# Transformer layers ending in a top-4 mixture of sixteen experts

A Trainium2 kernel in raw Bass, and a series of changes to it. Each change is traced through the code, then its result is given.

Each compute engine walks its own instruction stream, first over the shared list `prog` and then over the routed expert tiles, and only explicit semaphores order the streams. In the expert part the tensor engine transposes a tile of rows (banks 0 and 1), multiplies by the gate and up weights (banks 4 and 5), transposes the activated product (banks 2 and 3) and applies the down weights (banks 6 and 7). ACT copies the transposes out of PSUM and applies `Silu`, while the vector engine forms the product in `mul` and scales the result rows by `wts` in `y_copy`. Tiles alternate between two halves of each tile buffer, with steps 0 to 3 written out and a `Fori` loop after them. The slot tokens in `idrow` are transposed once near the start and copied into `ids` and `wts`, and `s_ids` announces them.

## The inputs

The reference program's inputs, by name, type and shape:

~~~text
x: float32 [16, 64, 512]
ctx_4096: float32 [16, 64, 512]
L0_ffn_U1: float32 [512, 128]
L0_ffn_V1: float32 [128, 2752]
L0_ffn_U2: float32 [1376, 128]
L0_ffn_V2: float32 [128, 512]
L0_ffn_b1: float32 [2752]
L0_ffn_b2: float32 [512]
L1_xattn_Wq: float32 [1536, 512]
L1_xattn_Wk: float32 [384, 512]
L1_xattn_Wv: float32 [384, 512]
L1_xattn_Wo: float32 [512, 1536]
L1_ffn_gate_w: float32 [16, 512]
L1_ffn_bias: float32 [16]
L1_ffn_Wg: float32 [16, 256, 512]
L1_ffn_Wu: float32 [16, 256, 512]
L1_ffn_Wd: float32 [16, 512, 256]
L1_ffn_Sg: float32 [256, 512]
L1_ffn_Su: float32 [256, 512]
L1_ffn_Sd: float32 [512, 256]
~~~

## The kernel

This version passes the check below. Parts that the changes do not touch are left out, as marked.

~~~python
from contextlib import ExitStack
import concourse.bass as bass
from concourse import mybir
F32 = mybir.dt.float32
I32 = mybir.dt.int32
U32 = mybir.dt.uint32
ALU = mybir.AluOpType
ACT = mybir.ActivationFunctionType
AX_X = mybir.AxisListType.X
P = 128
B, S, D = 16, 64, 512
T = B * S
J = T // P
KC = D // P
DH = 8
RANK, INTER = 128, 1376
NF = -(-INTER // P)
LASTF = INTER - (NF - 1) * P
G, HG, HD = 4, 4, 96
NQT = G * 3
E, I, TOPK = 16, 256, 4
EW = (KC + I // P) * D
COLS = (48, 48, 48, 48, E, E)
COL0 = (0, 48, 96, 144, 192, 208)
TW = 224
TILES = T * TOPK // P + E - 1
RING = 4
EARLY = 4
EPS = 1e-5
SCALE = float(HD) ** -0.5
def build(nc, x_d, ctx_d, ctxT_d, cst_d, u1_d, v1_d, u2_d, v2_d, b1_d, b2_d,
          wq_d, wk_d, wv_d, wo_d, gw_d, gb_d, we_d, ws_d, free_d, out_d):
    slot_d = nc.dram_tensor("slot_rows", ((P + 1) * P, D), F32, kind="Internal").ap()
    blocks_d = slot_d.rearrange("(c p) d -> c p d", p=P)
    id_d = nc.dram_tensor("slots", (P, 2 * P), F32, kind="Internal").ap()
    with ExitStack() as stack:
        def sb(name, shape, dt=F32):
            return stack.enter_context(nc.sbuf_tensor(name, shape, dt))
        def sem(name):
            return stack.enter_context(nc.semaphore(name))
# ... lines 41 to 48 left out
        zrow = sb("zrow", [P, 2, D])
        ident, blk8, tri, ones = (cst[:, i * P:(i + 1) * P] for i in range(4))
        c0 = 4 * P
        iota16 = cst[:, c0:c0 + 16]
# ... lines 53 to 135 left out
        ringi = sb("ringi", [P, E], I32)
        idrow = sb("idrow", [P, P, 2])
        ids = sb("ids", [P, P + 1], I32)
        wts = sb("wts", [P, P + 1])
        sidx = sb("sidx", [P, 2], I32)
        blank = rq[:, 7168:8192]
        ps = stack.enter_context(nc.psum_tensor("ps", [P, 8, 512], F32))
# ... lines 143 to 206 left out
        s_tab = sem("tables_done")
        s_idl = sem("slot_tokens_loaded")
        s_idt = sem("slot_tokens_transposed")
        s_ids = sem("slot_tokens_ready")
        s_hg = sem("shared_gate_up_done")
        s_hraw = sem("shared_gate_up_kept")
# ... lines 213 to 225 left out
        s_esil = sem("expert_silu_done")
        s_ez = sem("expert_act_done")
        s_tz = sem("act_transposed")
        s_tzc = sem("act_copied")
# ... lines 230 to 243 left out
        def unit():
            return ("kv", fill.pop(0))
# ... lines 246 to 267 left out
        for h in range(2):
            beside = {0: [(1, 6), (1, 7)], 1: [(2, j) for j in range(4)]}[h]
            for c in range(NF):
                prog.append(("f_gu", h, c))
                if h == 1 and c < 2:
                    prog += [("f_out", j) for j in ((1, 2), (3,))[c]]
                if c:
                    prog.append(("f_z", h, c - 1))
                i = c // 2
                if c % 2 == 0 and i < len(beside):
                    if beside[i] != (1, 6):
                        prog.append(("ln_stat", *beside[i]))
                if c % 2 == 1 and i < len(beside):
                    prog.append(("ln_z", *beside[i]))
                if c % 2 == 0 and 1 <= i <= len(beside):
                    prog.append(("ln_t", *beside[i - 1]))
            prog += [("f_z", h, NF - 1), ("f_oz", h)]
# ... lines 285 to 300 left out
        NU = 2 * B
        tail_of = ((10, 1, "ln_z"), (11, 2, "ln_t"), (12, 1, "gate"), (13, 1, "place"))
        WAY = [((7, 0, "op0"), (9, 0, "op1"), (9, 1, "ln_stat")) + tail_of,
# ... lines 304 to 306 left out
        def way(n, place):
            here = [(what, 3, j) if what[:3] == "ln_" else (what, j)
                    for j in range(J) for off, at, what in WAY[(j >= 4) + (j >= 5)] if at == place and n == 4 * j + off]
            prog.extend(sorted(here, key=lambda step: step[0] != "ln_z"))
        BESIDE = {25: (0,), 28: (1,), 29: (2,)}
        since = len(prog)
        for n in range(NU + 1):
# ... lines 314 to 321 left out
            q, r = n // 8, n % 8
            if q < 3 and r % 2 == 0:
                prog.append(("q", q + 1, r // 2))
            way(n, 0)
# ... lines 326 to 338 left out
        def order(kinds):
            return {step: i for i, step in enumerate(p for p in prog if p[0] in kinds)}
        TRN = order(("a_t", "ln_t", "t", "gate", "place", "count"))
        KVN = order(("kv",))
        LNN = order(("ln_z",))
        STN = order(("a_stat", "ln_stat"))
        block = stack.enter_context(nc.Block())
        def halves(unit):
            return slice(S * unit[-1], S * unit[-1] + S)
        def shared_down(j):
            return ps[:, (6 if j < J - 2 else 4) + j % 2, :]
# ... lines 350 to 422 left out
        def _(pool):
            def link(ins, n=[0]):
                n[0] += 1
                ins.then_inc(chain_p, 1)
                pool.wait_ge(chain_p, n[0])
# ... lines 428 to 433 left out
            def root(col):
                stats[0] += 1
                pool.wait_ge(s_stat, stats[0])
                link(pool.tensor_scalar(ve[:, col:col + 1], mv[:, col, 1:2], EPS, None, ALU.add))
                pool.tensor_tensor(rstd[:, col:col + 1], ve[:, col:col + 1], half[:, :], ALU.pow).then_inc(s_rstd, 1)
            def place_ids(j):
                for k in range(TOPK):
                    if j:
                        pool.wait_ge(s_sc[k], 16 * j)
                    pool.indirect_dma_start(
                        out=id_d.rearrange("a (b c) -> (a b) c", c=2),
                        out_offset=bass.IndirectOffsetOnAxis(ap=sloti[:, j, k:k + 1], axis=0),
                        in_=tokw[:, j, k, :], in_offset=None).then_inc(s_sc[k], 16)
            for step in prog:
# ... lines 448 to 453 left out
                elif step[0] == "ln_stat":
                    root(J * step[1] + step[2])
                    if step[1] == 3 and step[2] >= J - 2:
                        place_ids(step[2] - 2)
                elif step[0] == "ln_z" and step[1] == 1:
                    j = step[2]
                    if j == 0:
# ... lines 461 to 480 left out
            for k in range(TOPK):
                pool.wait_ge(s_sc[k], 16 * J)
            pool.dma_start(idrow[:, :, :].rearrange("p a c -> p (a c)"), id_d).then_inc(s_idl, 16)
            pool.wait_ge(s_tabl, 1)
            pool.wait_ge(s_tab, 1)
            pool.wait_ge(s_ids, 1)
            pool.wait_ge(s_free, 1)
            pool.wait_ge(s_pad, 16)
            pool.wait_ge(s_out, 16 * J)
            def add_rows(i, par, before):
                col = pool.value_load(tab[0:1, bass.ds(i, 1)], min_val=0, max_val=P)
                if not isinstance(i, int) or i >= 2:
                    pool.wait_ge(s_ys[par], i * 8 if par == 0 else i * 8 - 8)
                pool.tensor_copy(sidx[:, par:par + 1], ids[:, bass.ds(col, 1)]).then_inc(s_si, 1)
                if before is not None:
                    pool.wait_ge(s_ys[1 - par], before)
# ... lines 497 to 502 left out
            def rows_before(i):
                return pool.value_load(tab[0:1, bass.ds(i + COL0[3], 1)], min_val=16, max_val=8 * TILES + 16)
# ... lines 505 to 515 left out
        def _(act):
# ... lines 517 to 523 left out
            def copied(step, dst):
                n = TRN[step]
                act.wait_ge(s_tr, n + 1)
                act.copy(dst, ps[:, n % 2, :] if len(dst.shape) == 2 else
                         ps[:, n % 2, :].rearrange("p (k t) -> p k t", k=KC)).then_inc(s_trc, 1)
            def out_rows(j):
                act.wait_ge(s_x4, j + 1)
                act.dma_start(out_d[j * P:(j + 1) * P, :], xr[:, j, :]).then_inc(s_out, 16)
            for step in prog:
# ... lines 533 to 556 left out
                elif kind == "kv":
# ... lines 558 to 561 left out
                    if unit[0] == "k":
                        _, t, h, _ = unit
                        bs = slice(8 * h, 8 * h + 8)
                        act.copy(kT[0:HD, t, bs, halves(unit)],
                                 bank[0:HD, :].rearrange("p (b s) -> p b s", b=8))
                        act.copy(kT[32 * t:32 * t + 32, 3, bs, halves(unit)],
                                 bank[HD:P, :].rearrange("p (b s) -> p b s", b=8)).then_inc(s_prc, 1)
                    else:
                        j = unit[1]
                        act.copy(v[halves(unit), 2 * j, :], bank[0:S, 0:G * HD])
                        act.copy(v[halves(unit), 2 * j + 1, :], bank[S:P, 0:G * HD]).then_inc(s_prc, 1)
                elif kind == "f_in":
                    h = step[1]
                    act.wait_ge(s_pt, h + 1)
                    act.copy(pT, ps[:, 7, :]).then_inc(s_ptc, 1)
                elif kind == "f_gu":
                    _, h, c = step
# ... lines 579 to 587 left out
                elif kind == "f_oz":
                    act.wait_ge(s_oz, step[1] + 1)
                    act.copy(oz, ps[:, 6, :]).then_inc(s_ozc, 1)
                elif kind == "q":
                    _, q, g = step
                    if q == 1 and g == 0:
                        act.wait_ge(s_fill, 5 * 16)
                    act.wait_ge(s_q, 4 * q + g + 1)
                    act.copy(qT[0:HD, q % 2, :, 4 * g:4 * g + 3, :].rearrange("p b h s -> p h b s"),
                             ps[0:HD, 4:6, :].rearrange("p a b -> p (a b)")[:, 0:768]
                             .rearrange("p (h b s) -> p h b s", h=3, b=4)).then_inc(s_qca, 1)
# ... lines 599 to 620 left out
                elif kind in ("place", "count"):
                    n = TRN[step]
                    act.wait_ge(s_tr, n + 1)
                    if kind == "count":
                        act.copy(nE, ps[:, n % 2, 0:E]).then_inc(s_trc, 1)
                    else:
                        if step[1]:
                            act.wait_ge(s_sl, step[1])
                        act.copy(pos[:, :], ps[:, n % 2, 0:E]).then_inc(s_trc, 1)
                elif kind == "sh_gu":
                    j = step[1]
                    act.wait_ge(s_hg, j + 1)
                    if j < EARLY:
                        act.copy(graw[:, j, :], ps[:, 4 + j % 2, :]).then_inc(s_hraw, 1)
                    else:
                        act.wait_ge(s_hz, j - 1)
                        act.activation(sg[:, j % 2, :], ps[:, 4 + j % 2, 0:I], ACT.Silu).then_inc(s_hsil, 1)
                elif kind == "sh_silu":
                    j = step[1]
                    act.wait_ge(s_hraw, j + 1)
                    if j >= 2:
                        act.wait_ge(s_hz, j - 1)
                    act.activation(sg[:, j % 2, :], graw[:, j, 0:I], ACT.Silu).then_inc(s_hsil, 1)
                elif kind == "sh_t":
                    j = step[1]
                    act.wait_ge(s_ht, j + 1)
                    act.copy(zgT[:, j % 2, :], ps[:, 2 + j % 2, 0:I]).then_inc(s_htc, 1)
                elif kind == "tables":
                    act.wait_ge(s_tabt, 1)
                    act.copy(tab[:, :], ps[0:1, 1, 0:TW]).then_inc(s_tab, 1)
                elif kind == "sh_d" and step[1] >= 3:
                    out_rows(step[1] - 3)
            def x_copy(i, par):
                act.wait_ge(s_tx, i + 1)
                act.copy(xT[:, par, :], ps[:, par, :]).then_inc(s_txc, 1)
            def z_copy(i, par):
                act.wait_ge(s_tz, i + 1)
                act.copy(zgT[:, par, :], ps[:, 2 + par, 0:I]).then_inc(s_tzc, 1)
            def silu(i, par):
                act.wait_ge(s_eg, i + 1)
                act.activation(sg[:, par, :], ps[:, 4 + par, 0:I], ACT.Silu).then_inc(s_esil, 1)
            def x_load(i, par):
                block_of = act.value_load(tab[0:1, bass.ds(i, 1)], min_val=0, max_val=P)
                act.wait_ge(s_tx, i - 1)
                act.dma_start(xrow[:, par, :], blocks_d[bass.ds(block_of, 1), :, :].rearrange("a p d -> (a p) d"))\
                    .then_inc(s_gx[par], 16)
            x_copy(0, 0)
            act.wait_ge(s_tabl, 1)
            act.wait_ge(s_tab, 1)
            tail = act.value_load(head[0:1, 4:5], min_val=28, max_val=TILES - 3)
            def act_step(i, par, more=True):
                x_copy(i + 1, 1 - par)
                if not isinstance(i, int) or i:
                    z_copy(i - 1, 1 - par)
                if more:
                    x_load(i + 3, 1 - par)
                silu(i, par)
            x_load(2, 0)
            act_step(0, 0)
            act.wait_ge(s_idt, 1)
            act.copy(ids[:, 0:P], ps[:, 7, 0:P])
            act.copy(wts[:, 0:P], ps[:, 7, P:2 * P]).then_inc(s_ids, 1)
            for i in range(1, 4):
                act_step(i, i % 2)
            with act.Fori(4, tail, 2) as n:
                act_step(n, 0)
                act_step(n + 1, 1)
            act_step(tail, 0)
            act_step(tail + 1, 1, more=False)
            act_step(tail + 2, 0, more=False)
            z_copy(tail + 2, 0)
            silu(tail + 3, 1)
            z_copy(tail + 3, 1)
        @block.vector
        def _(dve):
            count = [0]
            def link(ins):
                count[0] += 1
                ins.then_inc(chain_v, 1)
                dve.wait_ge(chain_v, count[0])
            def probs(n):
                dve.wait_ge(s_p, n + 1)
                link(dve.reciprocal(srs[:, n % 4, :], ssum[:, n % 4, :]))
                dve.tensor_tensor(prob[:, n % 2, :, :], prob[:, n % 2, :, :],
                                  srs[:, n % 4, :].rearrange("p (u a) -> p u a", a=1).to_broadcast((P, 4, P)),
                                  ALU.mult).then_inc(s_pn, 1)
            def pick(row, j, to):
                link(dve.tensor_tensor(ohs[:, :, :], onehot[:, j, :, :],
                                       row.rearrange("p (a e) -> p a e", a=1).to_broadcast((P, TOPK, E)), ALU.mult))
                link(dve.tensor_reduce(to, ohs[:, :, :], AX_X, ALU.add))
            nt, used, endT, startT, ordi, ordx, skip, one, tmp = (tb[:, i, :] for i in range(1, 10))
            hit = tt[:, 0:E]
            ue = tt[:, E:2 * E]
            eu = tt[:, 2 * E:3 * E]
            def chosen(to, row, op, key, values):
                link(dve.scalar_tensor_tensor(hit, row, key, values, op, ALU.mult))
                return dve.tensor_reduce(to, hit, AX_X, ALU.add)
            def route_loads():
                dve.wait_ge(s_trc, TRN[("count",)] + 1)
                g8 = tt[:, 0:E * 8].rearrange("p (e m) -> p e m", m=8)
                link(dve.tensor_tensor(g8, nE.rearrange("p (e a) -> p e a", a=1).to_broadcast((P, E, 8)),
                                       m128.rearrange("p (a m) -> p a m", a=1).to_broadcast((P, E, 8)), ALU.is_gt))
                link(dve.tensor_reduce(nt, g8, AX_X, ALU.add))
                link(dve.tensor_scalar(used, nt, 0.0, None, ALU.is_gt))
                link(dve.tensor_tensor_scan(ordi, one, used, 0.0, ALU.mult, ALU.add))
                link(dve.tensor_tensor(ordx, ordi, used, ALU.subtract))
                link(dve.tensor_tensor(ue, used, iota16, ALU.mult))
                link(chosen(tf[:, 0:1], ordx, ALU.is_equal, 0.0, ue))
                link(chosen(tf[:, 1:2], ordx, ALU.is_equal, 1.0, ue))
                link(dve.tensor_copy(tf[:, 2:3], ordi[:, E - 1:E]))
# ... lines 731 to 755 left out
            def stat(col, src):
                link(dve.bn_stats(st[:, col % 2, :], src))
                dve.bn_aggr(mv[:, col, :], st[:, col % 2, :]).then_inc(s_stat, 1)
            for step in prog:
# ... lines 760 to 826 left out
                elif kind == "q":
                    _, q, g = step
                    if q == 1 and g == 0:
                        dve.wait_ge(s_fill, 5 * 16)
                    dve.wait_ge(s_q, 4 * q + g + 1)
# ... lines 832 to 846 left out
                elif kind == "pv":
# ... lines 848 to 851 left out
                    dve.wait_ge(s_o, n + 1)
                    if j >= 2 and b % 2 == 0 and hf == 0:
                        dve.wait_ge(s_op, j - 1)
                    src = ps[:, 6, :].rearrange("p (g h q) -> p g h q", g=2, h=HG)
# ... lines 856 to 865 left out
                elif kind == "gate_v":
                    j = step[1]
                    if j == 0:
# ... lines 869 to 871 left out
                        link(dve.tensor_copy(tokw[:, :, :, 0],
                                             tokid[:, 0:J].rearrange("p (j a) -> p j a", a=1).to_broadcast((P, J, TOPK))))
                        link(dve.tensor_copy(ids[:, P:P + 1], tokid[:, J:J + 1]))
                        link(dve.tensor_copy(ringi[:, :], ringo))
                        link(dve.memset(one, 1.0))
                        link(dve.memset(skip[:, 0:1], 0.0))
                        dve.memset(wts[:, P:P + 1], 0.0).then_inc(s_free, 1)
                    dve.wait_ge(s_trc, TRN[("gate", j)] + 1)
                    link(dve.tensor_scalar(gsc[:, 1, :], gsc[:, 0, :], 1.0, None, ALU.add))
# ... lines 881 to 886 left out
                                           idxf[:, 0:TOPK].rearrange("p (k a) -> p k a", a=1).to_broadcast((P, TOPK, E)),
                                           iota16.rearrange("p (a e) -> p a e", a=1).to_broadcast((P, TOPK, E)),
                                           ALU.is_equal))
                    link(dve.tensor_reduce(mask[:, j, :], onehot[:, j, :, :].rearrange("p k e -> p e k"), AX_X, ALU.add))
                    dve.tensor_tensor(mcum[:, j + 1, :], mcum[:, j, :], mask[:, j, :], ALU.add).then_inc(s_mk, 1)
                    link(dve.tensor_reduce(wsum[:, :], top8[:, 0:TOPK], AX_X, ALU.add))
                    link(dve.tensor_scalar(wsum[:, :], wsum[:, :], 1e-20, None, ALU.add))
                    link(dve.reciprocal(wsum[:, :], wsum[:, :]))
                    link(dve.tensor_scalar(tokw[:, j, :, 1], top8[:, 0:TOPK], wsum[:, 0:1], None, ALU.mult))
                elif kind == "place":
                    j = step[1]
                    dve.wait_ge(s_trc, TRN[step] + 1)
                    dve.wait_ge(s_mk, j + 1)
                    link(dve.tensor_tensor(slot[:, :], pos[:, :], iota16c, ALU.add))
                    pick(slot[:, :], j, slotf[:, :])
                    dve.tensor_copy(sloti[:, j, :], slotf[:, :]).then_inc(s_sl, 1)
                elif kind == "route":
                    (route_loads, route_columns)[step[1]]()
                elif kind == "sh_silu":
                    j = step[1]
                    dve.wait_ge(s_hsil, j + 1)
                    dve.tensor_tensor(zs[:, j, :], graw[:, j, I:2 * I], sg[:, j % 2, :], ALU.mult).then_inc(s_hz, 1)
                elif kind == "sh_gu" and step[1] >= EARLY:
                    j = step[1]
                    dve.wait_ge(s_hsil, j + 1)
                    dve.tensor_tensor(zs[:, j, :], ps[:, 4 + j % 2, I:2 * I], sg[:, j % 2, :],
                                      ALU.mult).then_inc(s_hz, 1)
                elif kind == "sh_d":
                    j = step[1]
                    dve.wait_ge(s_hd, j + 1)
                    dve.wait_ge(s_x3, j + 1)
                    dve.tensor_tensor(xr[:, j, :], shared_down(j), xr[:, j, :], ALU.add).then_inc(s_x4, 1)
            def mul(i, par):
                dve.wait_ge(s_esil, i + 1)
                dve.tensor_tensor(zg[:, par, :], ps[:, 4 + par, I:2 * I], sg[:, par, :], ALU.mult).then_inc(s_ez, 1)
            def column(i):
                return dve.value_load(tab[0:1, bass.ds(i, 1)], min_val=0, max_val=P)
            def y_copy(i, par):
                col = column(i)
                dve.wait_ge(s_ed, i + 2)
                if not isinstance(i, int) or i >= 2:
                    dve.wait_ge(s_ys[par], i * 8 if par == 0 else i * 8 - 8)
                dve.tensor_scalar(yrow[:, par, :], ps[:, 6 + par, :], wts[:, bass.ds(col, 1)], None,
                                  ALU.mult).then_inc(s_yc, 1)
            dve.wait_ge(s_tabl, 1)
            tail = dve.value_load(head[0:1, 4:5], min_val=28, max_val=TILES - 3)
            for i in range(4):
                if i == 2:
                    dve.wait_ge(s_ids, 1)
                if i >= 2:
                    y_copy(i - 2, i % 2)
                mul(i, i % 2)
            with dve.Fori(4, tail + 4, 2) as n:
                for i, par in ((n, 0), (n + 1, 1)):
                    y_copy(i - 2, par)
                    mul(i, par)
            for i in (0, 1):
                y_copy(tail + 2 + i, i)
        @block.tensor
        def _(pe):
            pe.wait_ge(s_cst, 16)
            def tbank(step):
                n = TRN[step]
                if n >= 2:
                    pe.wait_ge(s_trc, n - 1)
                return ps[:, n % 2, :]
            def transposes(bank, src, n):
                for c in range(n):
                    mm = pe.transpose(bank[:, c * P:(c + 1) * P], src[:, c * P:(c + 1) * P], ident)
                return mm
            def normed(layer, j):
                pe.wait_ge(s_trc, TRN[("ln_t", layer, j)] + 1)
            def dense(out, lhs, rhs, n):
                for k in range(n):
                    mm = pe.matmul(out, lhs(k), rhs(k), start=(k == 0), stop=(k == n - 1))
                return mm
            for step in prog:
                kind = step[0]
                if kind == "a_t":
                    j = step[1]
                    pe.wait_ge(s_ek, j + 1)
                    transposes(tbank(step), ek[:, j % 2, :], KC).then_inc(s_tr, 1)
                elif kind == "a_kvs":
                    j = step[1]
                    pe.wait_ge(s_trc, TRN[("a_t", j)] + 1)
                    pe.wait_ge(s_ct[j // 2], 16)
                    if j >= 2:
                        pe.wait_ge(s_kvm, j - 1)
                    dense(ps[:, 2 + j % 2, 0:P], lambda k: ekT[:, j % 2, k * P:(k + 1) * P],
                          lambda k: ctxT[:, k, j * P:(j + 1) * P], KC).then_inc(s_kvs, 1)
                elif kind == "a_out":
                    j = step[1]
                    pe.wait_ge(s_kvm, j + 1)
                    pe.wait_ge(s_eq, j + 1)
                    if j:
                        pe.wait_ge(s_ac, j)
                    pe.matmul(ps[:, 4, :], kvm[:, j % 2, :], eq[:, j % 2, :], start=True, stop=True)
                    pe.matmul(ps[:, 5, :], blk8, eq[:, j % 2, :], start=True, stop=True).then_inc(s_a, 1)
                elif kind == "kv":
# ... lines 986 to 1038 left out
                elif kind == "f_z":
# ... lines 1040 to 1043 left out
                    if (h, c) == (1, 0):
                        pe.wait_ge(s_x2, 3)
                    mm = pe.matmul(ps[:, 6, :], u2[0:m, c, :], ha[0:m, n % 2, :], start=(c == 0), stop=(c == NF - 1))
                    if c == NF - 1:
                        mm.then_inc(s_oz, 1)
                elif kind == "f_out":
                    j = step[1]
# ... lines 1051 to 1057 left out
                elif kind == "q":
# ... lines 1059 to 1068 left out
                    for t in range(3):
                        mm = dense(ps[:, 4 + t // 2, 256 * (t % 2):256 * (t % 2) + 256],
                                   lambda k: wq[:, k, (3 * g + t) * P:(3 * g + t + 1) * P],
                                   lambda k: zT[:, k, 256 * q:256 * q + 256], KC)
                    mm.then_inc(s_q, 1)
                elif kind == "s":
                    n = step[1]
# ... lines 1076 to 1083 left out
                    for u in range(4):
                        g = 2 * hf + u // 2
                        h0 = 4 * g + 2 * (u % 2)
                        mm = pe.matmul(ps[:, 2 + n % 2, u * P:(u + 1) * P],
                                       qT[0:HD, q % 2, b % 4, h0:h0 + 2, :].rearrange("p h s -> p (h s)"), kT[0:HD, g, b, :],
                                       start=True, stop=True)
                    mm.then_inc(s_s, 1)
                elif kind == "t":
                    n = step[1]
                    pe.wait_ge(s_pn, n + 1)
                    transposes(tbank(step), prob[:, n % 2, :, :].rearrange("p u s -> p (u s)"), 4).then_inc(s_tr, 1)
                elif kind == "pv":
# ... lines 1096 to 1100 left out
                    for g in range(2):
                        c0 = HD * (2 * hf + g)
                        mm = pe.matmul(ps[0:HD, 6, 256 * g:256 * g + 256], v[:, b, c0:c0 + HD],
                                       probT[:, n % 2, 256 * g:256 * g + 256], start=True, stop=True)
                    mm.then_inc(s_o, 1)
                elif kind in ("op0", "op1"):
                    j = step[1]
                    pe.wait_ge(s_oc, 4 * j + (3 if kind == "op0" else 4))
                    if kind == "op0":
                        if j == 0:
                            pe.wait_ge(s_wo, 16)
                        else:
                            pe.wait_ge(s_x3, j)
                    for m in range(NQT // 2 * int(kind[2]), NQT // 2 * (int(kind[2]) + 1)):
                        mm = pe.matmul(ps[:, 7, :], oT[:, j % 2, m, :], wo[:, m, :], start=(m == 0), stop=(m == NQT - 1))
                    if kind == "op1":
                        mm.then_inc(s_op, 1)
                elif kind == "gate":
                    j = step[1]
# ... lines 1120 to 1147 left out
                          lambda k: wsh[:, k * D:(k + 1) * D], KC).then_inc(s_hg, 1)
                elif kind == "sh_t":
                    j = step[1]
                    pe.wait_ge(s_hz, j + 1)
                    if j >= 2:
                        pe.wait_ge(s_htc, j - 1)
                    if j == 0:
                        pe.wait_ge(s_p, NU)
                    transposes(ps[:, 2 + j % 2, :], zs[:, j, :], I // P).then_inc(s_ht, 1)
                elif kind == "tables":
                    pe.wait_ge(s_tabc, 1)
                    pe.wait_ge(s_trc, len(TRN))
                    for c in range(6):
                        mm = pe.matmul(ps[0:1, 1, COL0[c]:COL0[c] + COLS[c]], cols[:, c:c + 1], ident[:, 0:COLS[c]],
                                       start=True, stop=True)
                    mm.then_inc(s_tabt, 1)
                elif kind == "sh_d" and step[1] < J - 1:
                    j = step[1]
                    pe.wait_ge(s_htc, j + 1)
                    if j == 0:
                        pe.wait_ge(s_oc, NU)
                        pe.wait_ge(s_x3, J)
                    if 2 <= j < J - 2:
                        pe.wait_ge(s_x4, j - 1)
                    dense(shared_down(j), lambda c: zgT[:, j % 2, c * P:(c + 1) * P],
                          lambda c: wsh[:, (KC + c) * D:(KC + c + 1) * D], I // P).then_inc(s_hd, 1)
            def last_down():
                j = J - 1
                pe.wait_ge(s_htc, j + 1)
                dense(shared_down(j), lambda c: zgT[:, j % 2, c * P:(c + 1) * P],
                      lambda c: wsh[:, (KC + c) * D:(KC + c + 1) * D], I // P).then_inc(s_hd, 1)
            def up(sem, value):
                if not isinstance(value, int) or value > 0:
                    pe.wait_ge(sem, value)
            def rows_in(i, par):
                pe.wait_ge(s_gx[par], i * 8 + (16 if par == 0 else 8))
                up(s_txc, i - 1)
                transposes(ps[:, par, :], xrow[:, par, :], KC).then_inc(s_tx, 1)
            def slot_of(i):
                return pe.value_load(tab[0:1, bass.ds(i + 96, 1)], min_val=0, max_val=(RING - 1) * EW)
            def load_of(i):
                return pe.value_load(tab[0:1, bass.ds(i + 48, 1)], min_val=1, max_val=E)
            def gate_up(i, par, load, at):
                pe.wait_ge(s_w, load)
                pe.wait_ge(s_txc, i + 1)
                up(s_ez, i - 1)
                dense(ps[:, 4 + par, :], lambda k: xT[:, par, k * P:(k + 1) * P],
                      lambda k: ering[:, bass.ds(at + k * D, D)], KC).then_inc(s_eg, 1)
            def act_in(i, par, copied):
                pe.wait_ge(s_ez, i + 1)
                up(s_tzc, copied)
                transposes(ps[:, 2 + par, :], zg[:, par, :], I // P).then_inc(s_tz, 1)
            def down(i, par, copied, at):
                pe.wait_ge(s_tzc, i + 1)
                up(s_yc, copied)
                dense(ps[:, 6 + par, :], lambda c: zgT[:, par, c * P:(c + 1) * P],
                      lambda c: ering[:, bass.ds(at + (KC + c) * D, D)], I // P).then_inc(s_ed, 1)
            pe.wait_ge(s_tabl, 1)
            pe.wait_ge(s_tab, 1)
            first = load_of(0), slot_of(0)
            last_down()
            def pe_step(i, par, copied=None):
                later = not isinstance(i, int)
                if later or i >= 2:
                    old = slot_of(i - 2)
                load, at = (load_of(i), slot_of(i)) if later or i else first
                if later or i >= 2:
                    down(i - 2, par, i - 3 if copied is None else copied, old)
                rows_in(i + 1, 1 - par)
                if later or i:
                    act_in(i - 1, 1 - par, i - 2)
                gate_up(i, par, load, at)
            pe.wait_ge(s_trc, len(TRN))
            rows_in(0, 0)
            pe.wait_ge(s_x4, J)
            pe.sem_inc(s_ed, 1)
            pe_step(0, 0)
            pe.wait_ge(s_idl, 16)
            for c in range(2):
                mm = pe.transpose(ps[:, 7, c * P:(c + 1) * P], idrow[:, :, c], ident)
            mm.then_inc(s_idt, 1)
            pe_step(1, 1)
            pe_step(2, 0)
            pe.wait_ge(s_ids, 1)
            pe_step(3, 1)
            tail = pe.value_load(head[0:1, 4:5], min_val=28, max_val=TILES - 3)
            with pe.Fori(4, tail + 2, 2) as n:
                pe_step(n, 0)
                pe_step(n + 1, 1)
            copied = pe.value_load(head[0:1, 3:4], min_val=27, max_val=TILES - 4)
            pe_step(tail + 2, 0, copied)
            old, load, at = slot_of(tail + 1), load_of(tail + 3), slot_of(tail + 3)
            down(tail + 1, 1, tail, old)
            act_in(tail + 2, 0, tail + 1)
            gate_up(tail + 3, 1, load, at)
            old = slot_of(tail + 2)
            down(tail + 2, 0, tail + 1, old)
            act_in(tail + 3, 1, tail + 2)
            down(tail + 3, 1, tail + 2, at)
_INS = ["x", "ctx", "ctxT", "consts", "U1", "V1", "U2", "V2", "b1", "b2", "Wq", "Wk", "Wv", "Wo",
        "gate", "bias", "experts", "shared", "free_slots"]
def kernel(**inputs):
    import numpy as np
    import concourse.bacc as bacc
    from concourse import mybir as _mybir
    from concourse.bass_utils import run_bass_kernel_spmd as run
    a = {k: np.asarray(v) for k, v in inputs.items()}
    f = np.float32
    def chunks(w):
        n = w.shape[0] // P
        return np.ascontiguousarray(w.reshape(n, P, -1).transpose(1, 0, 2).reshape(P, -1))
    order = []
    for g in range(G):
        for t in range(3):
            order += [(g * HG + t) * HD + d for d in range(HD)]
            order += [(g * HG + 3) * HD + 32 * t + d for d in range(32)]
    korder = []
    for t in range(3):
        korder += [t * HD + d for d in range(HD)] + [3 * HD + 32 * t + d for d in range(32)]
    ctx = a["ctx_4096"].reshape(T, D)
    u2 = np.zeros((NF * P, RANK), f)
    u2[:INTER] = a["L0_ffn_U2"]
    b1 = np.zeros((2, NF * P), f)
    b1[:, :INTER] = a["L0_ffn_b1"].reshape(2, INTER)
    i = np.arange(P)
    cst = np.zeros((P, 4 * P + 224), f)
    cst[:, 0:P] = np.eye(P)
    cst[:, P:2 * P] = (i[:, None] // DH == i[None, :] // DH)
    cst[:, 2 * P:3 * P] = (i[:, None] < i[None, :])
    cst[:, 3 * P:4 * P] = 1
# ... lines 1278 to 1288 left out
    def expert(g, u, d):
        gu = np.concatenate([g.T.reshape(KC, P, I), u.T.reshape(KC, P, I)], axis=2)
        return np.concatenate([gu.transpose(1, 0, 2).reshape(P, -1), chunks(d.T)], axis=1)
# ... lines 1292 to 1306 left out
    for name in _INS:
        arr = np.ascontiguousarray(host[name])
        arrays[f"in_{name}"] = arr
        args.append(nc.dram_tensor(f"in_{name}", arr.shape, _mybir.dt.from_np(arr.dtype), kind="ExternalInput").ap())
    out = nc.dram_tensor("out", (T + P, D), F32, kind="ExternalOutput").ap()
# ... lines 1312 to 1315 left out
~~~

## The check

Each version is built for the chip and then run in the instruction-level simulator with its race detector on. The run must end, and the outputs must be finite and agree with the reference within bounds. A version can fail by a data race (a PSUM bank conflict among them), a semaphore race, a deadlock, NaN or inf, wrong values, a read of memory that it has not written, or a refusal by the build. The simulator fills memory that was never written with NaN and refuses most reads of bytes that still belong to an earlier tile.

## Change 1, to the kernel above

~~~diff
--- before.py
+++ after.py
@@ -676,12 +676,12 @@
                     x_load(i + 3, 1 - par)
                 silu(i, par)
             x_load(2, 0)
-            act_step(0, 0)
+            for i in range(3):
+                act_step(i, i % 2)
             act.wait_ge(s_idt, 1)
-            act.copy(ids[:, 0:P], ps[:, 7, 0:P])
-            act.copy(wts[:, 0:P], ps[:, 7, P:2 * P]).then_inc(s_ids, 1)
-            for i in range(1, 4):
-                act_step(i, i % 2)
+            act.copy(wts[:, 0:P], ps[:, 5, P:2 * P])
+            act.copy(ids[:, 0:P], ps[:, 5, 0:P]).then_inc(s_ids, 1)
+            act_step(3, 1)
             with act.Fori(4, tail, 2) as n:
                 act_step(n, 0)
                 act_step(n + 1, 1)
@@ -1191,6 +1191,8 @@
                 pe.wait_ge(s_w, load)
                 pe.wait_ge(s_txc, i + 1)
                 up(s_ez, i - 1)
+                if isinstance(i, int) and i == 3:
+                    pe.wait_ge(s_ids, 1)
                 dense(ps[:, 4 + par, :], lambda k: xT[:, par, k * P:(k + 1) * P],
                       lambda k: ering[:, bass.ds(at + k * D, D)], KC).then_inc(s_eg, 1)
             def act_in(i, par, copied):
@@ -1222,13 +1224,13 @@
             pe.wait_ge(s_x4, J)
             pe.sem_inc(s_ed, 1)
             pe_step(0, 0)
-            pe.wait_ge(s_idl, 16)
-            for c in range(2):
-                mm = pe.transpose(ps[:, 7, c * P:(c + 1) * P], idrow[:, :, c], ident)
-            mm.then_inc(s_idt, 1)
             pe_step(1, 1)
             pe_step(2, 0)
-            pe.wait_ge(s_ids, 1)
+            pe.wait_ge(s_idl, 16)
+            pe.wait_ge(s_ez, 2)
+            for c in range(2):
+                mm = pe.transpose(ps[:, 5, c * P:(c + 1) * P], idrow[:, :, c], ident)
+            mm.then_inc(s_idt, 1)
             pe_step(3, 1)
             tail = pe.value_load(head[0:1, 4:5], min_val=28, max_val=TILES - 3)
             with pe.Fori(4, tail + 2, 2) as n:
~~~

The change moves the transposes of `idrow` from bank 7 after `pe_step(0, 0)` to bank 5 after `pe_step(2, 0)`, moves the copies into `wts` and `ids` to match, and adds waits on `s_ez` and `s_ids`. Two things are to be checked: whether bank 5 has no other user between the transposes and the copies, and whether every engine can reach `s_ids` without waiting in a circle.

`gate_up(1, 1)` fills bank 5; `silu(1, 1)` reads its columns `0:I` and `mul(1, 1)` its columns `I:2 * I`. That `mul` waits for `s_esil` at 2, which `silu(1, 1)` raises, and then brings `s_ez` to 2, so `pe.wait_ge(s_ez, 2)` stands behind both readers. The ACT copies wait for `s_idt`, carried by the second transpose. The next writer, `gate_up(3, 1)`, waits for `s_ids`, which the `ids` copy raises behind the `wts` copy in ACT's strict FIFO. The bank has one user at a time.

Through the transposes the tensor engine needs `s_txc` at 3, `s_tzc` at 1 and `s_ez` at 2. `act_step(1, 1)` completes the first two, and `mul(0, 0)` and `mul(1, 1)` precede `dve.wait_ge(s_ids, 1)`. `act_step(2, 0)` needs `s_tx` at 4, `s_tz` at 2 and `s_eg` at 3, all raised in `pe_step(2, 0)`. Pool starts the `idrow` load before its own wait on `s_ids`. No step towards `s_ids` depends on `s_ids`; afterwards `mul(2, 0)` supplies the `s_ez` count of 3 for `act_in(2, 0)`.

Verdict: it passes the check.

Result: the version passed the check.

## Change 2, on top of change 1

~~~diff
--- before.py
+++ after.py
@@ -930,12 +930,12 @@
                                   ALU.mult).then_inc(s_yc, 1)
             dve.wait_ge(s_tabl, 1)
             tail = dve.value_load(head[0:1, 4:5], min_val=28, max_val=TILES - 3)
-            for i in range(4):
-                if i == 2:
-                    dve.wait_ge(s_ids, 1)
-                if i >= 2:
-                    y_copy(i - 2, i % 2)
+            for i in range(3):
                 mul(i, i % 2)
+            dve.wait_ge(s_ids, 1)
+            y_copy(0, 0)
+            y_copy(1, 1)
+            mul(3, 1)
             with dve.Fori(4, tail + 4, 2) as n:
                 for i, par in ((n, 0), (n + 1, 1)):
                     y_copy(i - 2, par)
~~~

The change makes the vector engine run `mul(2, 0)` ahead of its wait on `s_ids`, then `y_copy(0, 0)`, `y_copy(1, 1)` and `mul(3, 1)`. Two things are to be checked: whether bank 5 stays protected by `s_ez` and `s_ids` from the transposes until the copies end, and whether `y_copy(1, 1)` can get its `s_ed` count while `mul(3, 1)` is still pending.

`silu(1, 1)` and `mul(1, 1)` read bank 5 after `gate_up(1, 1)`. Only `mul` raises `s_ez`, in the order 0, 1, 2, and `mul(1, 1)` follows `silu(1, 1)` through `s_esil`. The count of 2 therefore puts both reads before the transposes. The copies follow through `s_idt`. After them `gate_up(3, 1)` is the next writer, and its own `pe.wait_ge(s_ids, 1)` holds its matmuls, so the bank is covered even though `mul(2, 0)` no longer follows `s_ids`.

`y_copy(1, 1)` needs `s_ed` at 3, which is 1 from `pe.sem_inc(s_ed, 1)` plus `down(0, 0)` and `down(1, 1)`. `down(1, 1)` opens `pe_step(3, 1)` and waits for `s_tzc` at 2; `z_copy(1, 1)` lies in `act_step(2, 0)`, ahead of ACT's wait on `s_idt`, and needs `s_tz` at 2 from `pe_step(2, 0)`. With `copied` 0 there is no wait on `s_yc`. Behind it `act_in(2, 0)` takes `s_ez` at 3 from `mul(2, 0)`, and `gate_up(3, 1)` takes `s_ids` from ACT. `silu(3, 1)`, and thus `mul(3, 1)`, comes after these and none of them needs it, so no circle forms.

Verdict: it passes the check.

Result: the version passed the check.

## Change 3, on top of change 2

~~~diff
--- before.py
+++ after.py
@@ -1227,9 +1227,8 @@
             pe_step(1, 1)
             pe_step(2, 0)
             pe.wait_ge(s_idl, 16)
-            pe.wait_ge(s_ez, 2)
             for c in range(2):
-                mm = pe.transpose(ps[:, 5, c * P:(c + 1) * P], idrow[:, :, c], ident)
+                mm = pe.transpose(ps[:, 3, I + c * P:I + (c + 1) * P], idrow[:, :, c], ident)
             mm.then_inc(s_idt, 1)
             pe_step(3, 1)
             tail = pe.value_load(head[0:1, 4:5], min_val=28, max_val=TILES - 3)
~~~

The change sends the two transposes of `idrow` to columns `I` and up of bank 3 and removes the wait on `s_ez` before them. Two things are to be checked: whether the copies into `wts` and `ids` read the bytes that these transposes write, and whether no engine accesses bank 3, `z_copy(1, 1)` included, while the transposes write it.

The transposes now write `ps[:, 3, I + c * P:I + (c + 1) * P]`, columns 256 to 511 of bank 3. ACT still reads `ps[:, 5, P:2 * P]` and `ps[:, 5, 0:P]`, which hold the gate half left by `gate_up(1, 1)`. `wts` and `ids` would receive wrong contents. These copies stand behind `act.wait_ge(s_idt, 1)`, after all of `act_step(2, 0)`, so a fault inside that step is met first.

`act_in(1, 1)` in `pe_step(2, 0)` writes bank 3 and raises `s_tz` to 2. From there `z_copy(1, 1)` in `act_step(2, 0)` may read columns 0 to 255 of bank 3. Meanwhile the tensor engine passes `gate_up(2, 0)`, which asks for `s_txc` at 3 and `s_ez` at 1, and `pe.wait_ge(s_idl, 16)`. None of these follows `z_copy(1, 1)`: the `s_txc` count of 3 comes from `act_step(1, 1)`. The wait for `s_tzc` at 2 sits in `down(1, 1)`, after the transposes. The columns are disjoint, but the Trainium skill, "PSUM — Partial Sum Buffer", says two engines on one bank and quadrant collide regardless of columns. The read and the writes are unordered on bank 3.

Verdict: it fails with a data race.

Result: the version failed with a data race.

~~~text
PsumBankConflict: PSUM bank conflict (core 0): Activation READ(ps) and the earlier PE WRITE(ps) both use PSUM bank 3, partitions 0-31, and nothing orders them: the earlier instruction is PE instruction #1133 and engine Activation is only synchronized with PE instructions through #1127. Two engines may not access one 2048-byte PSUM bank within the same 32-partition quadrant at the same time, reads included and whether or not their bytes overlap (here partitions 0-127 on PE and 0-127 on Activation): the bank is one single-ported RAM per partition and the hardware does not arbitrate. On trn2 the NEFF runs to completion and NRT reports TRAINIUM_NC_ERROR_TYPE_PSUM_COLLISION (NRT_EXEC_COMPLETED_WITH_ERR, code 1004), a colliding read can return corrupted data and a colliding Activation or DVE write is mostly dropped; measured for every pairing of a PE write, an Activation read or write and a DVE read or write in one block, clean across quadrants and across banks. Order the two with a semaphore wait, or put them on different banks. (neuron-cc's scheduler fences such pairs, in a pass concourse does not run; Tile serializes the accesses to each PSUM bank.)
[cut]
~~~

## Change 4, on top of change 2

~~~diff
--- before.py
+++ after.py
@@ -1191,8 +1191,6 @@
                 pe.wait_ge(s_w, load)
                 pe.wait_ge(s_txc, i + 1)
                 up(s_ez, i - 1)
-                if isinstance(i, int) and i == 3:
-                    pe.wait_ge(s_ids, 1)
                 dense(ps[:, 4 + par, :], lambda k: xT[:, par, k * P:(k + 1) * P],
                       lambda k: ering[:, bass.ds(at + k * D, D)], KC).then_inc(s_eg, 1)
             def act_in(i, par, copied):
~~~

The change removes the wait on `s_ids` that the tensor engine made in `gate_up` before the matmuls of step 3. Two things are to be checked: whether the waits that remain in `pe_step(3, 1)` keep `gate_up` from writing bank 5 until the copies into `wts` and `ids` have finished, and whether all readers of `wts` and `ids` on other engines still wait for those copies.

ACT ends `act_step(2, 0)` with `silu(2, 0)`, waits for `s_idt`, and then copies `wts` and `ids` out of bank 5; only the second copy signals, through `s_ids`. In `pe_step(3, 1)`, `down(1, 1)` waits for `s_tzc` at 2 from `z_copy(1, 1)`. `rows_in(4, 0)` waits for `s_gx[0]` at 48 and `s_txc` at 3. `act_in(2, 0)` waits for `s_ez` at 3, and `mul(2, 0)` gives that before `dve.wait_ge(s_ids, 1)`, its one wait being on `s_esil` at 3 from `silu(2, 0)`. `gate_up(3, 1)` adds `s_txc` at 4 from `x_copy(3, 1)` and `s_ez` at 2; `s_w` is raised by neither copy. The tensor engine is thus ordered behind ACT through `silu(2, 0)`, and both copies come later. Its matmuls may write `ps[:, 5, :]` while the `ids` copy reads `ps[:, 5, 0:P]`.

On the vector engine every `y_copy` stands after `dve.wait_ge(s_ids, 1)`, and Pool has `pool.wait_ge(s_ids, 1)` before it uses `ids`, so those readers are still ordered. Bank 5 is not: the write and the read race, and the copied tokens can be corrupted.

Verdict: it fails with a data race.

Result: the version failed with a data race.

~~~text
PsumBankConflict: PSUM bank conflict (core 0): PE WRITE(ps) and the earlier Activation READ(ps) both use PSUM bank 5, partitions 0-31, and nothing orders them: the earlier instruction is Activation instruction #369 and engine PE is only synchronized with Activation instructions through #367. Two engines may not access one 2048-byte PSUM bank within the same 32-partition quadrant at the same time, reads included and whether or not their bytes overlap (here partitions 0-127 on Activation and 0-127 on PE): the bank is one single-ported RAM per partition and the hardware does not arbitrate. On trn2 the NEFF runs to completion and NRT reports TRAINIUM_NC_ERROR_TYPE_PSUM_COLLISION (NRT_EXEC_COMPLETED_WITH_ERR, code 1004), a colliding read can return corrupted data and a colliding Activation or DVE write is mostly dropped; measured for every pairing of a PE write, an Activation read or write and a DVE read or write in one block, clean across quadrants and across banks. Order the two with a semaphore wait, or put them on different banks. (neuron-cc's scheduler fences such pairs, in a pass concourse does not run; Tile serializes the accesses to each PSUM bank.)
[cut]
~~~
